# A change to a kernel

A Trainium2 kernel in raw Bass. Each change is traced through the code before it is run; then its result is given, and at the end why.

## The inputs

From the reference program:

~~~python
kernel_name = 'mk_flamingo_gated_d2_seqx_r8_606c4e'
~~~

The reference program's inputs, by name, type and shape:

~~~text
x: float32 [128, 64, 128]
ctx_1024: float32 [128, 64, 128]
mask_1x1xSxS2_ff0: float32 [1, 1, 64, 64]
mask_BxS2_bk1: bool [128, 64]
g_xattn: float32 [2]
g_ffn: float32 [2]
L0_xattn_Wq: float32 [128, 128]
L0_xattn_bq: float32 [128]
L0_xattn_Wk: float32 [128, 128]
L0_xattn_bk: float32 [128]
L0_xattn_Wv: float32 [128, 128]
L0_xattn_bv: float32 [128]
L0_xattn_Wo: float32 [128, 128]
L0_xattn_bo: float32 [128]
L0_ffn_router_w: float32 [8, 128]
L0_ffn_w_fc: float32 [8, 128, 512]
L0_ffn_b_fc: float32 [8, 512]
L0_ffn_w_proj: float32 [8, 512, 128]
L0_ffn_b_proj: float32 [8, 128]
L1_xattn_Wq: float32 [128, 128]
L1_xattn_bq: float32 [128]
L1_xattn_Wk: float32 [128, 128]
L1_xattn_bk: float32 [128]
L1_xattn_Wv: float32 [128, 128]
L1_xattn_bv: float32 [128]
L1_ffn_W1: float32 [512, 128]
L1_ffn_b1: float32 [512]
L1_ffn_W2: float32 [128, 512]
L1_ffn_b2: float32 [128]
~~~

## The kernel

This version passes the check below. Parts that the changes do not touch are left out, as marked.

~~~python
from contextlib import ExitStack
import concourse.bass as bass
from concourse import mybir
ALU = mybir.AluOpType
ACT = mybir.ActivationFunctionType
AX_X = mybir.AxisListType.X
F32 = mybir.dt.float32
F32R = mybir.dt.float32r
BF16 = mybir.dt.bfloat16
U8 = mybir.dt.uint8
U32 = mybir.dt.uint32
P = 128
BATCH, SEQ, DM = 128, 64, 128
NTOK = BATCH * SEQ
TILES = NTOK // P
QUAD = 4
SUPERS = TILES // QUAD
ST = QUAD * P
# ... lines 19 to 26 left out
def layer0_attention(nc, ctx, d, g, sb, sem):
# ... lines 28 to 31 left out
    qk_in, w_in, loaded, x_in = (g["layer0"][n] for n in ("qk_in", "w_in", "loaded", "x_in"))
    scales = g["layer0"]["scales"]
    stats, mean, rstd = g["stats"], g["mean"], g["rstd"]
    xn = sb("a_xn", [P, QUAD, DM], F32)
    xn_t = sb("a_xn_t", [P, ST], F32)
    ctx_t = sb("a_ctx_t", [P, 2, ST // SEQ, 2, SEQ], F32)
    qk = sb("a_qk", [P, 2, 2, ST], F32)
    parts = sb("a_parts", [P, 2, 2, 3, ST], BF16)
    stack = sb("a_stack", [P, 2, 2, GROUPS, ST], BF16)
    VALL = QUAD * 2 * VB
    vals = [sb(f"a_vals{u}", [P, VALL + SEQ], F32) for u in range(2)]
    probs = sb("a_probs", [P, 4, GROUPS, 2, SEQ], F32)
# ... lines 44 to 48 left out
    parked = nc.dram_tensor("a_parked", (2, 2, 3, P, ST), BF16, kind="Internal").ap()
    ps_s = [ctx.enter_context(nc.psum_tensor(f"a_ps_s{j}", [P, GROUPS, SEQ], F32)) for j in range(2)]
    ps_pt = [ctx.enter_context(nc.psum_tensor(f"a_ps_pt{j}", [P, 4, P], F32)) for j in range(2)]
    ps_1 = [ctx.enter_context(nc.psum_tensor(f"a_ps_1{j}", [P, ST], F32)) for j in range(2)]
    ps_o = ctx.enter_context(nc.psum_tensor("a_ps_o", [P, 2, 256], F32))
    ps_y = ctx.enter_context(nc.psum_tensor("a_ps_y", [P, 4, P], F32))
    held = sem("a_held")
    consts = sem("a_consts")
# ... lines 57 to 70 left out
    y_ps, x_out, stats_out = sem("a_y_ps"), sem("a_x_out"), sem("a_stats_out")
# ... lines 72 to 82 left out
    def hold(eng):
        eng.sem_inc(held, 1)
    def known(n):
        return isinstance(n, int)
# ... lines 87 to 128 left out
    def _(pool):
        for u in range(2):
            pool.memset(vals[u][:], 0.0).then_inc(consts, 1)
        pool.wait_ge(consts, 2)
        for u in range(2):
            for j in range(2):
                ones = vals[u][64 * j:64 * j + 64, 0:VALL].rearrange("p (n w) -> p n w", w=2 * VW)
                pool.memset(ones[:, :, VW * j + DH], 1.0).then_inc(consts, 1)
        pool.wait_ge(consts, 6)
        pool.wait_ge(w_in, 16 * 6)
        pool.tensor_scalar(mask[:], mask[:], FMAX, None, ALU.mult).then_inc(consts, 1)
        pool.tensor_scalar(bo[:], bo[:], tg[:, 0:1], None, ALU.mult).then_inc(consts, 1)
        pool.wait_ge(consts, 8)
        def step(s, u):
            if there(s + 1, SUPERS):
# ... lines 144 to 146 left out
                pool.tensor_tensor(xs, xs, bo[:].unsqueeze(1).broadcast_to([P, QUAD, DM]), ALU.add)\
                    .then_inc(bo_added, 1)
            n = s + 2
            for j in range(QUAD):
# ... lines 151 to 158 left out
                if there(t, TILES):
                    pool.wait_ge(top_ready, t + 1)
                    p = probs[:, j].rearrange("p g j k -> p (g j) k")
                    pool.tensor_tensor(p, p, top[:, j].unsqueeze(2).broadcast_to([P, HEADS, SEQ]),
# ... lines 163 to 165 left out
    def _(act):
        act.wait_ge(qk_in, 64)
        def step(s, u):
            n = s + 2
            for j in range(QUAD):
# ... lines 171 to 187 left out
                if there(n, SUPERS) and j == 0:
# ... lines 189 to 193 left out
                    act.activation(ctx_t[:, u], ps_1[1][:].rearrange("p (b k) -> p b k", k=SEQ).unsqueeze(2)
                                   .broadcast_to([P, ST // SEQ, 2, SEQ]), ACT.Copy).then_inc(ct_sb, 1)
# ... lines 196 to 204 left out
        sweep(act, step, lambda: scales_on_act(act, scales, 1))
    @block.tensor
    def _(pe):
        pe.wait_ge(qk_in, 64)
        def step(s, u):
            n, nv = s + 2, s + 1
            for j in range(QUAD):
# ... lines 212 to 222 left out
                if there(t, TILES):
# ... lines 224 to 228 left out
                    for gr in range(GROUPS):
                        for h in range(2):
                            for b in range(2):
                                at = slice(P * j + SEQ * b, P * j + SEQ * b + SEQ)
                                rows = slice(64 * h, 64 * h + 64)
                                mm = pe.matmul(ps_s[h][SEQ * b:SEQ * b + SEQ, gr, :],
# ... lines 235 to 237 left out
                if there(t - 3, TILES):
                    if later(t - 3, 1):
                        pe.wait_ge(x_out, t - 3)
# ... lines 241 to 261 left out
                if there(nv, SUPERS) and j == 2:
                    if not later(nv, 1):
                        pe.wait_ge(w_in, 16 * 6)
# ... lines 265 to 274 left out
                if there(t - 2, TILES):
# ... lines 276 to 280 left out
                    vv = vals[u if j >= 2 else 1 - u]
                    for gr in range(GROUPS):
# ... lines 283 to 285 left out
                        rhs = vv[:, c:c + 2 * VB].rearrange("p (b w) -> p b w", b=2)[:, :, 0:SEQ] if \
                            c + 2 * VB <= VALL + SEQ else None
                        if rhs is None:
                            rhs = vv[:, c - 2 * VB + VB + SEQ:c + VB + SEQ].rearrange(
                                "p (b w) -> p b w", b=2)[:, :, VB - SEQ:VB]
                        mm = pe.matmul(ps_o[:, :, 2 * VW * gr:2 * VW * gr + SEQ], probs_t[:, j % 2, gr, :],
# ... lines 292 to 298 left out
    def _(dve):
        def other_scales():
            for n, (first, end) in enumerate(X_LOADS):
                for t in range(max(first, FIRST), end):
                    if t == first:
                        dve.wait_ge(x_in[n], 16)
                    dve.bn_stats(stats[:, t], x_sb[:, t]).then_inc(scales["stats_out"], 1)
            scales_on_dve(dve, g, scales, 1, slice(FIRST, TILES))
            dve.wait_ge(scales["done"], 2)
            dve.wait_ge(consts, 8)
        def step(s, u):
            for j in range(QUAD):
                t = s * QUAD + j
                if there(t - 3, TILES):
# ... lines 313 to 315 left out
                    for b in range(2):
                        o = ps_o[SEQ * b:SEQ * b + SEQ, b, 0:VB].rearrange("p (h w) -> p h w", w=VW)
                        dve.reciprocal(rsum[SEQ * b:SEQ * b + SEQ, :], o[:, :, DH]).then_inc(rsum_ready, 1)
                    for b in range(2):
                        rows = slice(SEQ * b, SEQ * b + SEQ)
                        o = ps_o[rows, b, 0:VB].rearrange("p (h w) -> p h w", w=VW)
                        dve.wait_ge(rsum_ready, t * 2 - 5 + b)
                        dve.tensor_tensor(heads[rows], o[:, :, 0:DH],
                                          rsum[rows, :].unsqueeze(2).broadcast_to([SEQ, HEADS, DH]),
                                          ALU.mult).then_inc(o_sb, 1)
                if there(t - 4, TILES):
# ... lines 327 to 330 left out
                    dve.scalar_tensor_tensor(out=xs, in0=ps_y[:, 1, :], scalar=tg[:, 0:1], in1=xs,
                                             op0=ALU.mult, op1=ALU.add).then_inc(x_out, 1)
                    if j % 2:
                        for k in range(2):
                            dve.wait_ge(x_out, t - 4 + k)
                            tile = t - 5 + k
                            xs = x_sb[:, bass.ds(tile, 1), :].rearrange("p a c -> p (a c)")
                            dve.bn_stats(stats[:, bass.ds(tile, 1), :].rearrange("p a c -> p (a c)"), xs)\
                                .then_inc(stats_out, 1)
                n = s + 3
                if there(n, SUPERS) and j == 1:
                    if later(n, 1):
                        dve.wait_ge(xt_ps, n)
                    for k in range(QUAD):
                        tile = n * QUAD + k
                        xs = x_sb[:, bass.ds(tile, 1), :].rearrange("p a c -> p (a c)")
                        dve.tensor_scalar(xn[:, k, :], xs, mean[:, bass.ds(tile, 1)], rstd[:, bass.ds(tile, 1)],
                                          ALU.subtract, ALU.mult).then_inc(xn_ready, 1)
                nv = s + 1
                if there(nv, SUPERS) and j == 3:
                    if not later(nv, 1):
                        dve.wait_ge(consts, 6)
                        dve.wait_ge(w_in, 16 * 6)
                    for h in range(2):
                        dve.wait_ge(v_ps, nv * 2 + h + 1)
                        if later(nv, 2):
                            dve.wait_ge(o_ps, (nv - 1) * QUAD)
                        for r in range(2):
                            rows = slice(64 * r, 64 * r + 64)
                            out = vals[1 - u][rows, 4 * VB * h:4 * VB * h + 4 * VB].rearrange(
                                "p (n g w) -> p n g w", n=4, g=GROUPS)[:, :, :, VW * r:VW * r + DH]
                            src = ps_1[h][rows, :].rearrange("p (n g w) -> p n g w", n=4, g=GROUPS)
                            bias = bv[rows, :].rearrange("p (g w) -> p g w", g=GROUPS)
                            dve.tensor_tensor(out, src[:, :, :, DH * r:DH * r + DH],
                                              bias[:, :, DH * r:DH * r + DH].unsqueeze(1)
                                              .broadcast_to([64, 4, GROUPS, DH]), ALU.add).then_inc(v_sb, 1)
                if there(t, TILES):
                    dve.wait_ge(s_ps, t + 1)
                    if later(t, 4):
                        dve.wait_ge(pt_ps, t * 2 - 6)
                    for h in range(2):
                        dve.scalar_tensor_tensor(
                            out=probs[:, j, :, h, :], in0=ps_s[h][:], scalar=DH ** -0.5,
                            in1=mask[:].unsqueeze(1).broadcast_to([P, GROUPS, SEQ]),
                            op0=ALU.mult, op1=ALU.subtract).then_inc(s_sb, 1)
                    dve.wait_ge(s_sb, t * 2 + 2)
                    dve.tensor_reduce(top[:, j], probs[:, j].rearrange("p g j k -> p (g j) k"),
                                      AX_X, ALU.max).then_inc(top_ready, 1)
        sweep(dve, step, other_scales)
def sweep(eng, step, peeled=2):
    for s in range(-2, peeled):
        step(s, s % 2)
    with eng.Fori(0, (SUPERS - peeled - 2) // 2) as i:
        step(i * 2 + peeled, 0)
        step(i * 2 + peeled + 1, 1)
    for s in range(SUPERS - 2, SUPERS + 2):
        step(s, s % 2)
def there(n, count):
    return not isinstance(n, int) or 0 <= n < count
def later(n, least):
    return not isinstance(n, int) or n >= least
def row(x, tile):
    return x[:, bass.ds(tile, 1), :].rearrange("p a c -> p (a c)")
def layer1_attention(nc, ctx, d, g, sb, sem):
    x_sb, ident, tg = g["x_sb"], g["ident"], g["tanh_gates"]
    stats, mean, rstd = g["stats"], g["mean"], g["rstd"]
    scales = g["gather"]["scales"]
# ... lines 398 to 406 stand in the diff
    ntop = sb("c_ntop", [P, 2, QUAD], F32)
    probs = sb("c_probs", [P, 2, QUAD, P], F32)
    rsum = sb("c_rsum", [P, 2, QUAD], F32)
    gain = sb("c_gain", [P, 2, QUAD], F32)
    probs_t = sb("c_probs_t", [P, QUAD, P], F32)
    def bank(name):
# ... lines 413 to 419 stand in the diff
    pt_ps, pt_sb, o_ps, gain_step, x_out, stats_out = (
        sem(f"c_{n}") for n in ("pt_ps", "pt_sb", "o_ps", "gain_step", "x_out", "stats_out"))
    def hold(eng):
        eng.sem_inc(held, 1)
    block = ctx.enter_context(nc.Block())
    @block.sync
    def _(sp):
        def step(s, u):
            n = s + 2
            if there(n, SUPERS) and later(n, 1):
                sp.wait_ge(k_in, n * 16)
                hold(sp)
                if later(n, 2):
                    sp.wait_ge(s_ps, n - 1)
                    hold(sp)
                sp.dma_start(keys_t[:, u], g["keys_t"][:, bass.ds(n * ST, ST)]).then_inc(k_in, 16)
            n = s + 1
            if there(n, SUPERS) and later(n, 1):
                sp.wait_ge(v_in, n * 16)
                hold(sp)
                if later(n, 2):
                    sp.wait_ge(o_ps, n - 1)
                    hold(sp)
                sp.dma_start(vals[:, 1 - u], g["values"][:, bass.ds(n * QUAD, QUAD), :]).then_inc(v_in, 16)
        sweep(sp, step)
    @block.gpsimd
    def _(pool):
        def normalise(n):
            if later(n, 1):
                pool.wait_ge(xt_ps, n)
            if isinstance(n, int) and n == FIRST // QUAD:
                pool.wait_ge(scales["done"], 2)
            four = bass.ds(n * QUAD, QUAD)
            pool.tensor_tensor(xn[:], x_sb[:, four, :], mean[:, four].unsqueeze(2).broadcast_to([P, QUAD, DM]),
                               ALU.subtract).then_inc(x_less, 1)
            pool.wait_ge(x_less, n + 1)
            pool.tensor_tensor(xn[:], xn[:], rstd[:, four].unsqueeze(2).broadcast_to([P, QUAD, DM]),
# ... lines 457 to 471 stand in the diff
            if there(n, SUPERS):
                if later(n, 2):
                    pool.wait_ge(s_ps, n - 1)
                    hold(pool)
                pool.tensor_copy(term_k[0:1, u].rearrange("p t b k -> p (t b k)"),
                                 mask_u8[:, bass.ds(n, 1)].rearrange("p a k -> p (a k)")).then_inc(mask_ready, 1)
            if there(n, SUPERS) and (not isinstance(n, int) or n):
                normalise(n)
        sweep(pool, step)
    @block.scalar
    def _(act):
        act.wait_ge(w_in, 32)
        def step(s, u):
            if there(s - 1, SUPERS):
                act.wait_ge(pt_ps, s)
# ... lines 487 to 500 stand in the diff
                    act.activation(probs[:, u, k], ps_s[u][:, k], ACT.Exp, bias=ntop[:, u, k:k + 1],
                                   accum_out=rsum[:, u, k:k + 1]).then_inc(p_ready, 1)
            n = s + 2
            if there(n, SUPERS):
                act.wait_ge(xt_ps, n + 1)
                if later(n, 1):
                    act.wait_ge(q_ps, n)
                act.activation(xn_t[:], ps_x[:].rearrange("p a b -> p (a b)"), ACT.Copy).then_inc(xt_sb, 1)
        sweep(act, step)
        act.wait_ge(g["gather"]["wt_out"], 16)
# ... lines 511 to 517 stand in the diff
                if later(s - 1, 1):
                    pe.wait_ge(pt_sb, s - 1)
                for k in range(QUAD):
                    mm = pe.transpose(ps_pt[:, k], probs[:, 1 - u, k], ident[:])
                mm.then_inc(pt_ps, 1)
            n = s + 1
            if there(n, SUPERS):
                pe.wait_ge(xt_sb, n + 1)
                if later(n, 1):
                    pe.wait_ge(q_sb, n)
                pe.matmul(ps_q[:].rearrange("p a b -> p (a b)"), wq[:], xn_t[:], start=True, stop=True)\
                    .then_inc(q_ps, 1)
            if there(s - 1, SUPERS):
                pe.wait_ge(pt_sb, s)
                pe.wait_ge(v_in, s * 16)
                if later(s - 1, 2):
                    pe.wait_ge(x_out, s * 4 - 8)
                for k in range(QUAD):
                    mm = pe.matmul(ps_o[1 - u][:, k], probs_t[:, k], vals[:, 1 - u, k], start=True, stop=True)
                mm.then_inc(o_ps, 1)
            if there(n, SUPERS):
                pe.wait_ge(q_sb, n + 1)
                pe.wait_ge(k_in, n * 16 + 16)
                pe.wait_ge(mask_ready, n + 1)
                if later(n, 2):
                    pe.wait_ge(p_ready, n * 4 - 4)
                for k in range(QUAD):
                    tok = slice(P * k, P * k + P)
                    pe.matmul(ps_s[1 - u][:, k], q[:, tok], keys_t[:, 1 - u, tok], start=True, stop=False)
                    mm = pe.matmul(ps_s[1 - u][:, k], term_q[:],
                                   term_k[:, 1 - u, k].rearrange("p b k -> p (b k)"),
                                   start=False, stop=True)
                mm.then_inc(s_ps, 1)
            n = s + 2
            if there(n, SUPERS):
                pe.wait_ge(xn_ready, n + 1)
                if later(n, 1):
                    pe.wait_ge(xt_sb, n)
                for k in range(QUAD):
                    mm = pe.transpose(ps_x[:, k], xn[:, k], ident[:])
                mm.then_inc(xt_ps, 1)
        sweep(pe, step, peeled=4)
    @block.vector
    def _(dve):
        def step(s, u):
            if there(s - 1, SUPERS):
                dve.wait_ge(p_ready, s * 4)
                dve.reciprocal(gain[:, 1 - u], rsum[:, 1 - u]).then_inc(gain_step, 1)
                dve.wait_ge(gain_step, s * 2 - 1)
                dve.tensor_scalar(gain[:, 1 - u], gain[:, 1 - u], tg[:, 1:2], None, ALU.mult).then_inc(gain_step, 1)
            if there(s, SUPERS):
                dve.wait_ge(s_ps, s + 1)
                if later(s, 2):
                    dve.wait_ge(p_ready, s * 4 - 4)
                dve.tensor_reduce(ntop[:, u], ps_s[u][:], AX_X, ALU.max).then_inc(top_step, 1)
                dve.wait_ge(top_step, s + 1)
                dve.tensor_scalar(ntop[:, u], ntop[:, u], -1.0, None, ALU.mult).then_inc(top_ready, 1)
            p = s - 2
            if there(p, SUPERS):
                dve.wait_ge(gain_step, p * 2 + 2)
                dve.wait_ge(o_ps, p + 1)
                for k in range(QUAD):
                    xs = row(x_sb, p * QUAD + k)
                    dve.scalar_tensor_tensor(out=xs, in0=ps_o[u][:, k], scalar=gain[:, u, k:k + 1], in1=xs,
                                             op0=ALU.mult, op1=ALU.add).then_inc(x_out, 1)
                for k in range(QUAD):
                    dve.wait_ge(x_out, p * 4 + 1 + k)
# ... lines 585 to 595 left out
def layer1_ffn(nc, ctx, d, g, sb, sem):
    x_sb, ident, tg = g["x_sb"], g["ident"], g["tanh_gates"]
    mean, rstd = g["mean"], g["rstd"]
    hid = sb("d_hid", [P, SUPERS, CHUNKS, ST], F32)
# ... lines 600 to 612 left out
    xqt = sb("d_xqt", [P, 2, ST], BF16)
    hq = sb("d_hq", [P, 2, CHUNKS, ST], BF16)
    def qscale(dve, q, amax, namin, step, at):
        def then(ins, wait=True):
# ... lines 617 to 623 left out
        then(dve.tensor_tensor(q[:, 0:1], amax, namin, ALU.add))
        then(dve.tensor_scalar(q[:, 0:1], q[:, 0:1], 1.0 / 255.0, 1e-8, ALU.mult, ALU.max))
        then(dve.reciprocal(q[:, 1:2], q[:, 0:1]))
        then(dve.tensor_scalar(q[:, 2:3], namin, q[:, 1:2], MAGIC, ALU.mult, ALU.add))
        then(dve.tensor_scalar(q[:, 3:4], q[:, 2:3], MAGIC, QMIN, ALU.subtract, ALU.add))
        then(dve.tensor_scalar(q[:, 4:5], q[:, 3:4], QMIN, QMAX, ALU.max, ALU.min))
        then(dve.tensor_scalar(q[:, 5:6], q[:, 4:5], -1.0, QMIN, ALU.mult, ALU.add), wait=False)
        then(dve.tensor_scalar(q[:, 6:7], q[:, 4:5], -1.0, QMAX + MAGIC, ALU.mult, ALU.add), wait=False)
        then(dve.tensor_scalar(q[:, 8:9], q[:, 4:5], -1.0, QMIN + MAGIC, ALU.mult, ALU.add))
# ... lines 633 to 638 left out
    names = ("w_in", "held", "b2_ready", "ext", "peak_ready", "peaks_ready", "step", "x_scale",
             "n_ready", "xt_ready", "xq_ready", "xt_ps", "xt_sb", "h_ps", "h_sb", "hpeak_ready", "hp_ready", "hps_ready",
             "h_scale", "x_less", "b2_added", "t_ready", "c_ready", "hq_ready", "y_ps", "x_out", "stored")
    (w_in, held, b2_ready, ext_ready, peak_ready, peaks_ready, qstep, x_scale,
     n_ready, xt_ready, xq_ready, xt_ps, xt_sb, h_ps, h_sb, hpeak_ready, hp_ready, hps_ready,
     h_scale, x_less, b2_added, t_ready, c_ready, hq_ready, y_ps, x_out, stored) = (sem("d_" + n) for n in names)
    def hold(eng):
        eng.sem_inc(held, 1)
    out_view = d["out"].rearrange("(a b) s c -> (b s) a c", b=2)
    flat_x = x_sb[:].rearrange("p t c -> p (t c)")
    def tokens(s):
        return flat_x[:, bass.ds(s * ST, ST)]
    block = ctx.enter_context(nc.Block())
    @block.sync
    def _(sp):
        sp.dma_start(wqt[:], g["ffn_weights"]).then_inc(w_in, 16)
        sp.dma_start(b1[:], d["L1_ffn_b1"].rearrange("(a p) -> p a", p=P), allow_slow_non_contiguous=True).then_inc(w_in, 16)
        sp.dma_start(b2[:], d["L1_ffn_b2"].partition_broadcast(P)).then_inc(w_in, 16)
        with sp.Fori(0, SUPERS) as s:
            sp.wait_ge(x_out, s + 1)
# ... lines 659 to 663 left out
    def _(pool):
        pool.wait_ge(peak_ready, 2)
        pool.partition_all_reduce(peaks[:], peak[:], P, bass.bass_isa.ReduceOp.max).then_inc(peaks_ready, 1)
        pool.wait_ge(w_in, 48)
        pool.tensor_scalar(b2[:], b2[:], tg[:, 3:4], None, ALU.mult).then_inc(b2_ready, 1)
        pool.wait_ge(b2_ready, 1)
        def step(s, u):
            n = s + 2
            if there(n, SUPERS):
# ... lines 673 to 680 left out
                pool.tensor_tensor(x_sb[:, four, :], x_sb[:, four, :], b2[:].unsqueeze(1).broadcast_to([P, QUAD, DM]),
                                   ALU.add).then_inc(b2_added, 1)
# ... lines 683 to 686 left out
    def _(act):
        act.wait_ge(w_in, 48)
# ... lines 689 to 714 left out
    def _(pe):
        pe.wait_ge(w_in, 48)
# ... lines 717 to 733 left out
        def second(s, u):
            pe.wait_ge(hq_ready, s + 1)
            if later(s, 2):
                pe.wait_ge(x_out, s - 1)
# ... lines 738 to 748 left out
    def _(dve):
# ... lines 750 to 760 left out
        at = qscale(dve, qs[0], peaks[:, 0:1], peaks[:, 1:2], qstep, 0)
# ... lines 762 to 781 left out
        at = qscale(dve, qs[1], hps[:, 0:1], hps[:, 1:2], qstep, at)
# ... lines 783 to 797 left out
        def finish(s, u):
            dve.wait_ge(y_ps, s + 1)
            dve.wait_ge(b2_added, s + 1)
            dve.scalar_tensor_tensor(out=tokens(s), in0=ps_y[u][:].rearrange("p a b -> p (a b)"), scalar=outscale[:, 1:2],
                                     in1=tokens(s), op0=ALU.mult, op1=ALU.add).then_inc(x_out, 1)
# ... lines 803 to 812 left out
EXPERTS = 8
RT = ST
REGION = NTOK + RT
# ... lines 816 to 819 left out
def mixture(nc, ctx, d, g, sb, sem):
# ... lines 821 to 826 left out
    g["keys_t"] = nc.dram_tensor("m_keys_t", (P, NTOK), F32, kind="Internal").ap()
# ... lines 828 to 832 left out
def route(nc, ctx, d, g, sem, tokens_to, wall, ball, tables, ends):
    x_sb, ident, tg, mean, rstd = g["x_sb"], g["ident"], g["tanh_gates"], g["mean"], g["rstd"]
    def sb(name, shape, dt):
        return ctx.enter_context(nc.sbuf_tensor(name, shape, dt))
# ... lines 837 to 845 left out
    TE = [P, CT, EXPERTS]
    logits, work, first, second = (sb(f"r_{n}", TE, F32) for n in ("logits", "work", "first", "second"))
# ... lines 848 to 854 left out
    before = sb("r_before", [P, P], BF16)
# ... lines 856 to 860 left out
    end = sb("r_end", [P, EXPERTS], F32)
# ... lines 862 to 875 left out
    ctx_t = sb("r_ctx_t", [P, ST], F32)
    keys_t = sb("r_keys_t", [P, 2, ST], F32)
# ... lines 878 to 886 left out
    names = ("w_in", "b_in", "xn_ready", "xt_ps", "xt_sb", "copied", "l_ps", "l_sb", "rwt_ps", "rwt_sb", "bias_ps",
             "bias_sb", "hi", "lo", "consts", "step", "diff", "ratio", "chosen", "cn_ps", "ends_ready", "tables_ready",
             "ids", "place_ready", "sent", "padded", "held", "kv_in",
             "ctx_in", "ct_ps", "ct_sb", "k_ps", "k_sb", "v_ps", "v_raw", "v_sb", "kv_out")
    (w_in, b_in, xn_ready, xt_ps, xt_sb, copied, l_ps, l_sb, rwt_ps, rwt_sb, bias_ps,
     bias_sb, hi_done, lo_done, consts, step_done, diff, ratio, chosen_ready, cn_ps, ends_ready, tables_ready,
     ids, place_ready, sent, padded, held, kv_in,
     ctx_ready, ct_ps, ct_sb, k_ps, k_sb, v_ps, v_raw, v_sb, kv_out) = (sem("r_" + n) for n in names)
    raw_in = [sem(f"r_raw_in{u}") for u in range(2)]
    def hold(eng):
        eng.sem_inc(held, 1)
    def padding(eng, n, first):
        for columns, src in ((slice(0, DM), zeros[:].unsqueeze(1).broadcast_to([P, RT // P, DM])),
                             (slice(DM, RW), pad[:, n])):
            eng.dma_start(tokens_to[bass.ds(first, RT), columns].rearrange("(p r) w -> p r w", p=P), src)\
                .then_inc(padded, 16)
    def padding_of(eng, e):
        end = eng.value_load(ends[0:1, e:e + 1], min_val=e * REGION, max_val=e * REGION + NTOK)
        padding(eng, SPARE + e, end)
# ... lines 906 to 913 left out
    with nc.Block() as block:
        @block.sync
        def _(sp):
            sp.dma_start(rw[:], d["L0_ffn_router_w"]).then_inc(w_in, 16)
# ... lines 918 to 928 left out
            def store_keys_values(n, u):
# ... lines 930 to 934 left out
                sp.dma_start(g["keys_t"][:, bass.ds(n * ST, ST)], keys_t[:, u]).then_inc(kv_out, 16)
# ... lines 936 to 945 left out
            sp.wait_ge(consts, 6)
# ... lines 947 to 960 left out
        def _(pool):
            pool.memset(before[:], 1.0).then_inc(consts, 1)
            pool.memset(ones[:], 1.0).then_inc(consts, 1)
            pool.memset(pad[:], 0.0).then_inc(consts, 1)
            pool.memset(zeros[:], 0.0).then_inc(consts, 1)
            pool.wait_ge(consts, 4)
            pool.affine_select(out=before[:], in_=before[:], compare_op=ALU.is_gt, fill=0.0, base=0,
                               pattern=[[1, P]], channel_multiplier=-1).then_inc(consts, 1)
            pool.iota(pad[:, :, :, 0], pattern=[[RT, PADDED], [1, RT // P]], base=2 * NTOK, channel_multiplier=RT // P,
                      allow_small_or_imprecise_dtypes=True).then_inc(consts, 1)
            pool.iota(order[:], pattern=[[0, CT], [-1, EXPERTS]], base=EXPERTS, channel_multiplier=0,
                      allow_small_or_imprecise_dtypes=True).then_inc(consts, 1)
            pool.iota(tnum[:], pattern=[[1, ETILES]], base=0, channel_multiplier=0,
                      allow_small_or_imprecise_dtypes=True).then_inc(consts, 1)
            pool.iota(base[:], pattern=[[REGION, EXPERTS]], base=0, channel_multiplier=0,
                      allow_small_or_imprecise_dtypes=True).then_inc(consts, 1)
# ... lines 977 to 991 left out
        def _(act):
# ... lines 993 to 1009 left out
            def step(c, u):
                n = c + 1
                def keys(half):
# ... lines 1013 to 1020 left out
                    act.activation(keys_t[:, half], ps_k[:].rearrange("p a b -> p (a b)"), ACT.Identity,
# ... lines 1022 to 1051 left out
        def _(pe):
            pe.wait_ge(w_in, 16)
# ... lines 1054 to 1058 left out
            pe.wait_ge(consts, 5)
# ... lines 1060 to 1107 left out
        def _(dve):
# ... lines 1109 to 1111 left out
            def step(c, u):
# ... lines 1113 to 1121 left out
                def values_of(half):
# ... lines 1123 to 1126 left out
                    dve.tensor_tensor(values[:, half], ps_v[half][:], bv[:].unsqueeze(1).broadcast_to([P, QUAD, DM]),
                                      ALU.add).then_inc(v_raw, 1)
                if isinstance(c, int) and c == NCH:
# ... lines 1130 to 1144 left out
                for k, (src, hot) in enumerate(((logits, first), (work, second))):
# ... lines 1146 to 1150 left out
                    if k == 0:
                        then(dve.scalar_tensor_tensor(out=work[:], in0=first[:], scalar=-FMAX, in1=logits[:],
                                                      op0=ALU.mult, op1=ALU.add))
                then(dve.tensor_tensor(chosen[:], first[:], second[:], ALU.add))
# ... lines 1155 to 1163 left out
                then(dve.tensor_tensor_scan(upto[:].rearrange("p e t -> p (e t)"), resets[:].rearrange("p e t -> p (e t)"),
                                            total[:].rearrange("p e t -> p (e t)"), 0.0, ALU.mult, ALU.add))
                then(dve.tensor_tensor(upto[:], upto[:], wide_e(end[:]), ALU.add))
                then(dve.tensor_copy(end[:], upto[:, :, CT - 1]))
                then(dve.tensor_tensor(upto[:], upto[:], total[:], ALU.subtract))
                then(dve.tensor_tensor(work[:], counts[0], upto[:].rearrange("p e t -> p t e"), ALU.add))
                dve.wait_ge(ratio, c + 1)
                hold(dve)
                then(dve.tensor_scalar(gate[:, 0], gate[:, 1], 1.0, None, ALU.add))
# ... lines 1173 to 1175 left out
                for k, hot in enumerate((first, second)):
                    then(dve.tensor_copy(rows[:, bass.ds(c * CT, CT), k, DM + 1], gate[:, k]))
                    then(dve.tensor_tensor(hot[:], hot[:], work[:], ALU.mult))
                    then(dve.tensor_reduce(place[:, k], hot[:], AX_X, ALU.add))
# ... lines 1180 to 1187 left out
            dve.wait_ge(consts, 9)
            dve.wait_ge(ids, 4)
            dve.wait_ge(kv_in, 64)
            dve.memset(resets[:], 1.0).then_inc(consts, 1)
            dve.wait_ge(consts, 10)
            dve.memset(resets[:, :, 0], 0.0).then_inc(consts, 1)
            dve.tensor_copy(end[:], base[:]).then_inc(consts, 1)
            dve.wait_ge(consts, 12)
# ... lines 1196 to 1202 left out
            dve.tensor_copy(ends[:], end[0:1, :]).then_inc(ends_ready, 1)
            then(dve.tensor_tensor(count[:], end[:], base[:], ALU.subtract))
            then(dve.tensor_scalar(ntile[:], count[:], 1.0 / RT, (RT - 1.0) / RT - 0.5 + 0.5 / RT, ALU.mult, ALU.add))
            then(dve.tensor_scalar(ntile[:], ntile[:], MAGIC, MAGIC, ALU.add, ALU.subtract))
            then(dve.memset(skip[:], 1.0))
            then(dve.tensor_tensor_scan(tile_end[:], skip[:], ntile[:], 0.0, ALU.mult, ALU.add))
            then(dve.tensor_scalar(skip[:], ntile[:], -float(RT), float(REGION), ALU.mult, ALU.add))
            then(dve.tensor_scalar(trow[:], tnum[:], float(RT), None, ALU.mult))
            then(dve.memset(texp[:], 0.0))
            for e in range(EXPERTS):
                then(dve.tensor_scalar(past[:], tnum[:], tile_end[:, e:e + 1], None, ALU.is_ge))
                then(dve.scalar_tensor_tensor(out=trow[:], in0=past[:], scalar=skip[:, e:e + 1], in1=trow[:],
                                              op0=ALU.mult, op1=ALU.add))
                then(dve.tensor_tensor(texp[:], texp[:], past[:], ALU.add))
# ... lines 1217 to 1219 left out
def experts(nc, ctx, d, g, sem, tokens_to, results, wall, ball, tables):
    ident = g["ident"]
    def sb(name, shape, dt):
        return ctx.enter_context(nc.sbuf_tensor(name, shape, dt))
# ... lines 1224 to 1241 left out
    names = ("held", "up_in", "down_in", "rows_in", "xt_ps", "xt_hi", "xt_lo", "h_ps", "h_sb", "h_hi", "h_lo", "h_used",
             "meta_ready", "yt_sb", "yr_ps", "to_ready", "y_sb")
    (held, up_in, down_in, r_in, xt_ps, xt_hi, xt_lo, h_ps, h_sb, h_hi, h_lo, h_used,
     meta_ready, yt_sb, yr_ps, to_ready, y_sb) = (sem("e_" + n) for n in names)
    sent = [sem(f"e_sent{v}") for v in range(2)]
    def hold(eng):
        eng.sem_inc(held, 1)
# ... lines 1249 to 1257 left out
    with nc.Block() as block:
        @block.sync
        def _(sp):
            def step(t, u):
                n = t + 3
                if there(n, ETILES):
# ... lines 1264 to 1271 left out
                    first = sp.value_load(tables[0:1, 0, bass.ds(n, 1)], min_val=0,
                                          max_val=EXPERTS * REGION + (SPARE - 1) * RT)
                    sp.dma_start(rows_in[:, 1 - u], tokens_to[bass.ds(first, RT), :]
# ... lines 1275 to 1394 left out
                    if there(n, ETILES):
                        up(c)
                    if there(t, ETILES):
                        down(c)
                    if c == 0:
                        if there(m, ETILES):
                            pe.wait_ge(r_in, m * 16 + 16)
                            if later(m, 1):
                                pe.wait_ge(xt_lo, m)
                            for r in range(NR):
                                mm = pe.transpose(ps_x[:, r], rows_in[:, u, r, 0:DM], ident[:])
                            mm.then_inc(xt_ps, 1)
                        if there(t - 1, ETILES):
                            pe.wait_ge(yt_sb, t)
                            if later(t - 1, 1):
                                pe.wait_ge(y_sb, t * 4 - 4)
                            for r in range(NR):
                                mm = pe.transpose(ps_r[:, r], yt[:, P * r:P * r + P], ident[:])
                            mm.then_inc(yr_ps, 1)
            tiles(pe, step)
        @block.vector
        def _(dve):
            def step(t, u):
                n, m = t + 1, t + 2
                def split(c):
                    dve.wait_ge(h_sb, n * 4 + c + 1)
                    if later(n, 1):
                        dve.wait_ge(h_used, t * 4 + c + 1)
                    dve.tensor_copy(hp[:, c, 0], h[:, c % 2]).then_inc(h_hi, 1)
                    dve.wait_ge(h_hi, n * 4 + c + 1)
                    dve.tensor_tensor(hp[:, c, 1], h[:, c % 2], hp[:, c, 0].bitcast(F32),
                                      ALU.subtract).then_inc(h_lo, 1)
                if there(n, ETILES):
                    split(0)
                if there(m, ETILES):
                    dve.wait_ge(r_in, m * 16 + 16)
                    hold(dve)
                    dve.tensor_copy(to_all[:, bass.ds(m, 1)].rearrange("p a r -> p (a r)"), rows_in[:, u, :, DM])\
                        .then_inc(meta_ready, 1)
                    dve.tensor_copy(weight[:, bass.ds(m, 1)].rearrange("p a r -> p (a r)"),
                                    rows_in[:, u, :, DM + 1]).then_inc(meta_ready, 1)
                    dve.wait_ge(xt_hi, m + 1)
                    if later(m, 2):
                        dve.wait_ge(h_ps, m * 4 - 4)
                    dve.tensor_tensor(xt[:, u, 1], ps_x[:].rearrange("p r t -> p (r t)"),
                                      xt[:, u, 0].bitcast(F32), ALU.subtract).then_inc(xt_lo, 1)
                if there(n, ETILES):
                    split(1)
                    split(2)
                    split(3)
            tiles(dve, step)
TWO_LOADS = ((0, 1), (1, 2), (2, 3), (3, 6), (6, 9), (9, 12), (12, 14), (14, 16))
def gather(nc, ctx, d, g, sb, sem):
    x_sb, stats, ident, wscale = g["x_sb"], g["stats"], g["ident"], g["wscale"]
    two = sb("f_two", [P, SUPERS, QUAD, 2, DM], F32)
    w = sb("f_w", [P, 2, CHUNKS, P], F32)
    wt = sb("f_wt", [P, 2, CHUNKS, P], BF16)
    wpeak = sb("f_wpeak", [P, 2], F32)
    wpeaks = sb("f_wpeaks", [P, 2], F32)
# ... lines 1454 to 1460 stand in the diff
    scales = scale_buffers(sb, sem, "mid")
    ps_w = [ctx.enter_context(nc.psum_tensor(f"f_ps_w{n}", [P, CHUNKS, P], F32)) for n in range(2)]
    view = g["results"][0:2 * NTOK, :].rearrange("(t p k) c -> p t k c", p=P, k=2)
    wt_dram = g["ffn_weights"] = nc.dram_tensor("f_wt_dram", (P, 2, CHUNKS, P), BF16, kind="Internal").ap()
# ... lines 1465 to 1472 stand in the diff
        pool.tensor_tensor(two[:, four, :, 0], two[:, four, :, 0], two[:, four, :, 1], ALU.add).then_inc(added, 1)
# ... lines 1474 to 1480 stand in the diff
        dve.wait_ge(x_out, n + 1)
        for t in range(first * QUAD, end * QUAD):
            dve.bn_stats(stats[:, t], x_sb[:, t]).then_inc(scales["stats_out"], 1)
# ... lines 1484 to 1490 stand in the diff
            add_to_x(dve, n)
            if n > FIRST_LOADS:
                row_stats(dve, n - 1)
        row_stats(dve, len(TWO_LOADS) - 1)
        scales_on_dve(dve, g, scales, 1, slice(FIRST, TILES))
    g["gather"] = {"other_sums": other_sums, "other_rows": other_rows, "scales": scales, "wt_out": wt_out}
    block = ctx.enter_context(nc.Block())
    @block.sync
    def _(sp):
        sp.dma_start(w[:, 0], d["L1_ffn_W1"].rearrange("(a p) c -> p a c", p=P)).then_inc(w_in, 16)
        sp.dma_start(w[:, 1], d["L1_ffn_W2"].rearrange("c (a p) -> c a p", p=P)).then_inc(w_in, 16)
        for n, (first, end) in enumerate(TWO_LOADS):
            if n == FIRST_LOADS:
                sp.dma_start(early["wq"][:], d["L1_xattn_Wq"]).then_inc(early["w_in"], 16)
                sp.dma_start(early["bq"][:], d["L1_xattn_bq"].rearrange("(p a) -> p a", a=1)).then_inc(early["w_in"], 16)
                sp.dma_start(early["mask_u8"][:], d["mask_BxS2_bk1"].rearrange("(a s b) k -> a s (b k)", a=1, s=SUPERS))\
                    .then_inc(early["m_in"], 16)
                sp.dma_start(early["keys_t"][:, 0], g["keys_t"][:, 0:ST]).then_inc(early["k_in"], 16)
                sp.dma_start(early["vals"][:, 0], g["values"][:, 0:QUAD, :]).then_inc(early["v_in"], 16)
            sp.dma_start(two[:, first:end].rearrange("p s t k c -> p (s t) k c"), view[:, QUAD * first:QUAD * end])\
                .then_inc(two_in[n], 16)
    @block.gpsimd
# ... lines 1513 to 1518 stand in the diff
            sum_two(pool, n)
    @block.scalar
    def _(act):
        act.wait_ge(consts, 2)
        for n in range(2):
            act.wait_ge(scaled, 2)
            act.activation(w[:, n], w[:, n], ACT.Identity, scale=winv[:, n:n + 1], bias=magic[:, 0:1]).then_inc(w_ready, 1)
        scales_on_act(act, scales, 0)
        for n in range(2):
            act.wait_ge(wt_ps, n + 1)
            act.activation(wt[:, n], ps_w[n][:], ACT.Identity, bias=magic[:, 1:2]).then_inc(wt_sb, 1)
        act.wait_ge(wt_sb, 2)
        act.dma_start(wt_dram, wt[:]).then_inc(wt_out, 16)
    @block.tensor
    def _(pe):
        for n in range(2):
            pe.wait_ge(clamped, n + 1)
            for c in range(CHUNKS):
                mm = pe.transpose(ps_w[n][:, c], w[:, n, c], ident[:])
            mm.then_inc(wt_ps, 1)
    @block.vector
    def _(dve):
        dve.wait_ge(w_in, 32)
        for n in range(2):
            dve.tensor_reduce(wpeak[:, n:n + 1], w[:, n].rearrange("p a b -> p (a b)"), AX_X, ALU.max,
                              apply_absolute_value=True).then_inc(wpeak_ready, 1)
        dve.wait_ge(wpeaks_ready, 1)
        dve.tensor_scalar(wscale[:], wpeaks[:], 1.0 / 127.0, 1e-8, ALU.mult, ALU.max).then_inc(scaled, 1)
        dve.wait_ge(scaled, 1)
        dve.reciprocal(winv[:], wscale[:]).then_inc(scaled, 1)
        for n in range(FIRST_LOADS):
            add_to_x(dve, n)
            if n:
                row_stats(dve, n - 1)
        row_stats(dve, FIRST_LOADS - 1)
        scales_on_dve(dve, g, scales, 0, slice(0, FIRST))
        for n in range(2):
            dve.wait_ge(w_ready, n + 1)
            dve.tensor_scalar(w[:, n], w[:, n], MAGIC - 127.0, MAGIC + 127.0, ALU.max, ALU.min).then_inc(clamped, 1)
FIRST = 3 * QUAD
X_LOADS = [(t, t + QUAD) for t in range(0, FIRST, QUAD)] + [(t, t + 13) for t in range(FIRST, TILES, 13)]
def setup(nc, ctx, d, g, sb, sem):
    x_sb, stats, ident, tg = g["x_sb"], g["stats"], g["ident"], g["tanh_gates"]
    w = g["layer0"] = {n: sb(f"a_{n}", [P, DM], F32) for n in ("wq", "wk", "wv", "wo", "bv", "bo")}
    w.update({n: sb(f"a_{n}", [P, 1], F32) for n in ("bq", "bk")})
    w["mask"] = sb("a_mask", [P, SEQ], F32)
    w["ctx_in"] = sb("a_ctx_in", [P, 2, QUAD, DM], F32)
    w.update({n: sem(f"a_{n}") for n in ("qk_in", "w_in", "loaded")})
    x_in = w["x_in"] = [sem(f"x_in{n}") for n in range(len(X_LOADS))]
    scales = w["scales"] = scale_buffers(sb, sem, "first")
    gates_in, ident_step, gates_ready = sem("gates_in"), sem("ident_step"), sem("gates_ready")
    x_view = d["x"].rearrange("(a b) s c -> (b s) a c", b=2)
    ctx_view = d["ctx_1024"].rearrange("(a b) s c -> (b s) a c", b=2)
    block = ctx.enter_context(nc.Block())
    @block.sync
    def _(sp):
        def load_x(n):
            first, end = X_LOADS[n]
            sp.dma_start(x_sb[:, first:end, :], x_view[:, first:end, :]).then_inc(x_in[n], 16)
# ... lines 1578 to 1586 left out
        for n in "vo":
            sp.dma_start(w["w" + n][:], d["L0_xattn_W" + n]).then_inc(w["w_in"], 16)
            sp.dma_start(w["b" + n][:], d["L0_xattn_b" + n].partition_broadcast(P)).then_inc(w["w_in"], 16)
        for b in range(2):
            sp.dma_start(w["mask"][SEQ * b:SEQ * b + SEQ, :],
                         d["mask_1x1xSxS2_ff0"].rearrange("a b q k -> (a b q) k")).then_inc(w["w_in"], 16)
# ... lines 1593 to 1601 left out
    def _(act):
        scales_on_act(act, scales, 0)
# ... lines 1604 to 1606 left out
    def _(dve):
        for n in range(FIRST // QUAD):
            dve.wait_ge(x_in[n], 16)
            for t in range(*X_LOADS[n]):
                dve.bn_stats(stats[:, t], x_sb[:, t]).then_inc(scales["stats_out"], 1)
        scales_on_dve(dve, g, scales, 0, slice(0, FIRST))
def scale_buffers(sb, sem, name):
    room = {n: sb(f"ln_{n}_{name}", [P, TILES], F32) for n in ("diff", "var")}
    room.update({n: sem(f"ln_{n}_{name}") for n in ("stats_out", "step", "var_ready", "std_ready", "done")})
    return room
def scales_on_dve(dve, g, room, nth, tiles):
# ... lines 1618 to 1622 left out
    dve.tensor_tensor(mean, stats[:, :, 1], stats[:, :, 4], ALU.add).then_inc(step, 1)
    dve.tensor_tensor(diff, stats[:, :, 1], stats[:, :, 4], ALU.subtract).then_inc(step, 1)
    dve.tensor_tensor(var, stats[:, :, 2], stats[:, :, 5], ALU.add).then_inc(step, 1)
# ... lines 1626 to 1630 left out
    dve.tensor_scalar(var, var, 1.0 / DM, LN_EPS, ALU.mult, ALU.add).then_inc(step, 1)
    dve.wait_ge(step, nth * 6 + 6)
    dve.scalar_tensor_tensor(out=var, in0=diff, scalar=0.25, in1=var,
                             op0=ALU.mult, op1=ALU.add).then_inc(room["var_ready"], 1)
    dve.wait_ge(room["std_ready"], nth + 1)
    dve.reciprocal(rstd, var).then_inc(room["done"], 1)
def scales_on_act(act, room, nth, tiles=None):
    tiles = tiles or (slice(0, FIRST), slice(FIRST, TILES))[nth]
    act.wait_ge(room["var_ready"], nth + 1)
    act.activation(room["var"][:, tiles], room["var"][:, tiles], ACT.Sqrt).then_inc(room["std_ready"], 1)
def layernorm_scales(nc, ctx, d, g, sb, sem):
# ... lines 1642 to 1649 left out
    def _(act):
        scales_on_act(act, room, 0, every)
# ... lines 1652 to 1675 left out
                def sb(name, shape, dt):
                    return shared.enter_context(nc.sbuf_tensor(name, shape, dt))
                def sem(name):
                    group_sems.append(nc.alloc_semaphore(name=name))
                    return group_sems[-1]
# ... lines 1681 to 1691 left out
def kernel(**inputs):
# ... lines 1693 to 1702 left out
    d["out"] = nc.dram_tensor("out_dram", (BATCH, SEQ, DM), F32, kind="ExternalOutput").ap()
# ... lines 1704 to 1706 left out
~~~

## The check

Each version is built for the chip and then run in the instruction-level simulator with its race detector on. The run must end, and the outputs must be finite and agree with the reference within bounds. A version can fail by a data race, a semaphore race, a deadlock, NaN or inf, wrong values, a read of memory that it has not written, or a refusal by the build. The simulator fills memory that was never written with NaN and refuses most reads of bytes that still belong to an earlier tile.

## Change 1, to the kernel above

~~~diff
--- before.py
+++ after.py
@@ -398,9 +398,7 @@
     early = g["layer1"]
     wq, bq, mask_u8, keys_t, vals = (early[n] for n in ("wq", "bq", "mask_u8", "keys_t", "vals"))
     w_in, m_in, k_in, v_in = (early[n] for n in ("w_in", "m_in", "k_in", "v_in"))
-    TERMS = 65
-    term_k = sb("c_term_k", [TERMS, 2, QUAD, 2, SEQ], BF16)
-    term_q = sb("c_term_q", [TERMS, P], BF16)
+    term_k, term_q, terms = (early[n] for n in ("term_k", "term_q", "terms"))
     xn = sb("c_xn", [P, QUAD, DM], F32)
     xn_t = sb("c_xn_t", [P, ST], F32)
     q = sb("c_q", [P, ST], F32)
@@ -413,7 +411,7 @@
         return ctx.enter_context(nc.psum_tensor(name, [P, QUAD, P], F32))
     ps_x, ps_q, ps_pt = (bank(f"c_ps_{n}") for n in ("x", "q", "pt"))
     ps_s, ps_o = ([bank(f"c_ps_{n}{u}") for u in range(2)] for n in "so")
-    held, terms, mask_ready = (sem(f"c_{n}") for n in ("held", "terms", "mask_ready"))
+    held, mask_ready = (sem(f"c_{n}") for n in ("held", "mask_ready"))
     x_less, xn_ready, xt_ps, xt_sb = (sem(f"c_{n}") for n in ("x_less", "xn_ready", "xt_ps", "xt_sb"))
     q_ps, q_sb = (sem(f"c_{n}") for n in ("q_ps", "q_sb"))
     s_ps, top_step, top_ready, p_ready = (sem(f"c_{n}") for n in ("s_ps", "top_step", "top_ready", "p_ready"))
@@ -457,15 +455,6 @@
                                ALU.mult).then_inc(xn_ready, 1)
         normalise(0)
         g["gather"]["other_sums"](pool)
-        pool.memset(term_k[:], 0.0).then_inc(terms, 1)
-        pool.memset(term_q[:], 0.0).then_inc(terms, 1)
-        pool.wait_ge(terms, 2)
-        for u in range(2):
-            pool.memset(term_k[32:33, u, :, 1, :], -1e30).then_inc(terms, 1)
-            pool.memset(term_k[64:65, u, :, 0, :], -1e30).then_inc(terms, 1)
-        pool.memset(term_q[0:1, :], 1.0).then_inc(terms, 1)
-        pool.memset(term_q[32:33, 0:SEQ], 1.0).then_inc(terms, 1)
-        pool.memset(term_q[64:65, SEQ:P], 1.0).then_inc(terms, 1)
         pool.wait_ge(m_in, 16)
         def step(s, u):
             n = s + 2
@@ -487,14 +476,14 @@
                 if later(s - 1, 1):
                     act.wait_ge(o_ps, s - 1)
                 act.activation(probs_t[:], ps_pt[:], ACT.Copy).then_inc(pt_sb, 1)
+            if isinstance(s, int) and s == 0:
+                scales_on_act(act, scales, 1)
             n = s + 1
             if there(n, SUPERS):
                 act.wait_ge(q_ps, n + 1)
                 if later(n, 1):
                     act.wait_ge(s_ps, n)
                 act.activation(q[:], ps_q[:].rearrange("p a b -> p (a b)"), ACT.Identity, bias=bq[:, 0:1]).then_inc(q_sb, 1)
-            if isinstance(s, int) and s == 0:
-                scales_on_act(act, scales, 1)
             if there(s, SUPERS):
                 act.wait_ge(top_ready, s + 1)
                 for k in range(QUAD):
@@ -511,7 +500,6 @@
     @block.tensor
     def _(pe):
         pe.wait_ge(w_in, 32)
-        pe.wait_ge(terms, 9)
         def step(s, u):
             if there(s - 1, SUPERS):
                 pe.wait_ge(p_ready, s * 4)
@@ -1454,7 +1442,7 @@
     winv = sb("f_winv", [P, 2], F32)
     magic = sb("f_magic", [P, 2], F32)
     two_in = [sem(f"f_two_in{n}") for n in range(len(TWO_LOADS))]
-    added, x_out = sem("f_added"), sem("f_x_out")
+    added, summed, x_out = sem("f_added"), sem("f_summed"), sem("f_x_out")
     w_in, consts, wpeak_ready, wpeaks_ready, scaled, w_ready, clamped, wt_ps, wt_sb, wt_out = (
         sem("f_" + n) for n in ("w_in", "consts", "wpeak_ready", "wpeaks_ready", "scaled", "w_ready", "clamped",
                                 "wt_ps", "wt_sb", "wt_out"))
@@ -1465,8 +1453,9 @@
     early = g["layer1"] = {
         "wq": sb("c_wq", [P, DM], F32), "bq": sb("c_bq", [P, 1], F32),
         "mask_u8": sb("c_mask_u8", [1, SUPERS, ST], U8),
-        "keys_t": sb("c_keys_t", [P, 2, ST], F32), "vals": sb("c_vals", [P, 2, QUAD, DM], F32)}
-    early.update({n: sem(f"c_{n}") for n in ("w_in", "m_in", "k_in", "v_in")})
+        "keys_t": sb("c_keys_t", [P, 2, ST], F32), "vals": sb("c_vals", [P, 2, QUAD, DM], F32),
+        "term_k": sb("c_term_k", [65, 2, QUAD, 2, SEQ], BF16), "term_q": sb("c_term_q", [65, P], BF16)}
+    early.update({n: sem(f"c_{n}") for n in ("w_in", "m_in", "k_in", "v_in", "terms")})
     def sum_two(pool, n):
         four = slice(*TWO_LOADS[n])
         pool.wait_ge(two_in[n], 16)
@@ -1474,7 +1463,13 @@
     def add_to_x(dve, n):
         first, end = TWO_LOADS[n]
         xs = x_sb[:, first * QUAD:end * QUAD, :].rearrange("p (s t) c -> p s t c", t=QUAD)
-        dve.wait_ge(added, n + 1)
+        if n == FIRST_LOADS:
+            dve.wait_ge(two_in[n], 16)
+            dve.tensor_tensor(two[:, first:end, :, 0], two[:, first:end, :, 0], two[:, first:end, :, 1], ALU.add)\
+                .then_inc(summed, 1)
+            dve.wait_ge(summed, 1)
+        else:
+            dve.wait_ge(added, n + 1 if n < FIRST_LOADS else n)
         dve.tensor_tensor(xs, xs, two[:, first:end, :, 0], ALU.add).then_inc(x_out, 1)
     def row_stats(dve, n):
         first, end = TWO_LOADS[n]
@@ -1484,7 +1479,7 @@
     FIRST_LOADS = FIRST // QUAD
     assert TWO_LOADS[FIRST_LOADS][0] == FIRST_LOADS
     def other_sums(pool):
-        for n in range(FIRST_LOADS, len(TWO_LOADS)):
+        for n in range(FIRST_LOADS + 1, len(TWO_LOADS)):
             sum_two(pool, n)
     def other_rows(dve):
         for n in range(FIRST_LOADS, len(TWO_LOADS)):
@@ -1513,6 +1508,18 @@
     def _(pool):
         pool.memset(magic[:, 0:1], MAGIC).then_inc(consts, 1)
         pool.memset(magic[:, 1:2], -MAGIC).then_inc(consts, 1)
+        pool.wait_ge(consts, 2)
+        term_k, term_q, terms = early["term_k"], early["term_q"], early["terms"]
+        pool.memset(term_k[:], 0.0).then_inc(terms, 1)
+        pool.memset(term_q[:], 0.0).then_inc(terms, 1)
+        pool.wait_ge(terms, 2)
+        for u in range(2):
+            pool.memset(term_k[32:33, u, :, 1, :], -1e30).then_inc(terms, 1)
+            pool.memset(term_k[64:65, u, :, 0, :], -1e30).then_inc(terms, 1)
+        pool.memset(term_q[0:1, :], 1.0).then_inc(terms, 1)
+        pool.memset(term_q[32:33, 0:SEQ], 1.0).then_inc(terms, 1)
+        pool.memset(term_q[64:65, SEQ:P], 1.0).then_inc(terms, 1)
+        pool.wait_ge(terms, 9)
         pool.wait_ge(wpeak_ready, 2)
         pool.partition_all_reduce(wpeaks[:], wpeak[:], P, bass.bass_isa.ReduceOp.max).then_inc(wpeaks_ready, 1)
         for n in range(FIRST_LOADS):
~~~

### Trace

1. Hunks in order.
- Hunk 1: layer 1 takes `term_k`, `term_q`, `terms` from `early` instead of allocating them.
- Hunk 2: `terms` leaves the layer-1 semaphores; `held`, `mask_ready` stay.
- Hunk 3: nine memsets and `wait_ge(terms, 2)` leave layer 1's Pool code.
- Hunk 4: `scales_on_act(act, scales, 1)` moves ahead of the q activation at s=0.
- Hunk 5: PE loses `wait_ge(terms, 9)`.
- Hunk 6: new semaphore `summed`.
- Hunk 7: `early` allocates `term_k` [65,2,4,2,64] BF16, `term_q` [65,128] BF16 and `c_terms`.
- Hunk 8: at n=3 DVE sums the two halves of `two[:, 3:6]`; the `added` thresholds change.
- Hunk 9: `other_sums` starts at n=4.
- Hunk 10: gather's Pool does the memsets, with waits on `consts` 2, `terms` 2 and `terms` 9.

2. Names. Layer 1 looks up `"term_k", "term_q", "terms"`; the dict supplies the first two and `early.update({... "terms"})` the third. `TERMS` is gone, and 65 is now a literal. Any use of `TERMS` in left-out lines cannot be seen; no printed line uses it. `add_to_x` uses `FIRST_LOADS`, assigned later in `gather`, but the function is called only after that assignment, so the closure resolves. `summed` is bound before `add_to_x` is defined.

3. Shapes and lifetime. `term_k` takes 2·4·2·64·2 = 2048 bytes and `term_q` 256 bytes per partition, as before. Like `keys_t`, they come from gather's `sb` and are used by layer 1, so the lifetime that serves `early["keys_t"]` serves them. The memsets sit on partitions 0, 32 and 64, all SBUF, legal for Pool. The allocation moves earlier, with no growth where gather and layer 1 are live together.

4. Count on `terms`. Two full memsets give 2. The u loop gives 2·2 = 4, making 6, and three on `term_q` give 9. `pool.wait_ge(terms, 2)` can be met only by the first two, since the other seven are issued after it. The skill's GPSIMD Engine Reference says consecutive Pool instructions do not order the Q7 cores. Here the zeroing and the row writes are separated by the wait of 2, and the row writes are mutually disjoint: `term_k` rows 32 and 64, `term_q` rows 0, 32 and 64. The wait of 9 is then reachable.

5. Does PE read the terms unordered, now that `pe.wait_ge(terms, 9)` is gone? The first reader is PE at s=-1, n=0: `pe.wait_ge(mask_ready, n + 1)`, that is 1, before the matmul on `term_q[:]` and `term_k[:, 1 - u, k]`. The increment to 1 comes from Pool's `tensor_copy(term_k[0:1, u]...)` at s=-2. On Pool's queue that instruction comes after gather's `pool.wait_ge(terms, 9)`, which observed completion of all nine memsets. So `mask_ready` ≥ 1 implies all nine are done, and the removed wait is carried by another edge. The same wait orders the row-0 copy after the zeroing of row 0. In the middle, s=4, the n=5 matmul waits for `mask_ready` 6, a later value of the same chain.

6. Who might still use those bytes when gather's Pool writes them? Gather already writes `magic` and loads `w`, `keys_t` into fresh allocations in the same stage. The preceding printed stage, `experts`, runs inside `with nc.Block() as block`. The group code between them is left out; nothing printed puts an earlier user beside the new memsets.

7. `consts` in gather: the two magic memsets give 2; ACT waits for 2 and Pool now also does. Pool's next dependency, `wpeak_ready` 2, comes from DVE after `w_in` 32. DVE's `wait_ge(wpeaks_ready, 1)` needs Pool, which needs only its own memsets first. No cycle forms.

8. `added` values. Pool's gather loop does n=0,1,2, giving 1,2,3; DVE waits n+1 = 1,2,3. `other_sums` now does n=4,5,6,7, giving 4,5,6,7. DVE's threshold is `n` for n>3: 4,5,6,7. Each matches, first to last. Could the wait of 4 be met by some other sum? Only Pool increments `added`, in loop order, and the fourth increment belongs to n=4. Completion order of Pool's instructions is the same question the old code posed at threshold n+1; the skill describes the Pool queue as strict FIFO, and each instruction's completion joins all eight cores.

9. The new DVE sum at n=3. `dve.wait_ge(two_in[n], 16)`: the semaphore `two_in[3]` has one DMA of 16, so 16 means all data landed, as the DMA page states. Output and in0 are the same elements, in1 the other k half: an exact elementwise overlap, with shape [P,3,4,128] for all three. Both SBUF inputs start at partition 0, so the quadrant hang does not apply. `summed` reaches 1 and DVE waits for it before reading `two[..., 0]`. VectorE: DVE Perf Modes warns that a same-engine read after write needs such a wait; `dve.wait_ge(summed, 1)` supplies it.

10. Does Pool still touch `two[:, 3:6]`? `range(FIRST_LOADS + 1, len(TWO_LOADS))` starts at 4, rows 6:9. Regions are disjoint. The `x_out` count stays one per `add_to_x`: 4 after n=3, and `row_stats(3)` waits for n+1 = 4. At the end n=7 gives 8, awaited by `row_stats(7)`. DVE's x_sb write covers tiles 12 to 23; Pool's `normalise(0..2)` reads tiles 0 to 11. `normalise(3)` waits for `scales["done"]` 2, which follows DVE's whole `other_rows`.

11. The moved `scales_on_act`. Could it deadlock? ACT at s=0 now waits `var_ready` 2 before producing `q_sb` 2. `var_ready` 2 comes from DVE in `other_rows`, whose call is in left-out lines. What bounds it: ACT's `probs` for s=0 already came after this call, and DVE at s=1 waits `p_ready` 4, so DVE must call `other_rows` before that wait. Up to there DVE waits only for `s_ps` 1.

12. Is `s_ps` 1 independent of `q_sb` 2? PE at s=-1 needs `q_sb` 1 (ACT s=-1), `k_in` 16 and `mask_ready` 1 (Pool s=-2, after `other_sums`). PE waits for `q_sb` 2 only at s=0, after `s_ps` 1. Pool's `other_sums` needs only `two_in` loads and follows `normalise(0)`, which precedes every s=0 step. DVE's `other_rows` needs `two_in[3]`, `added` 4 to 7 and its own `x_out`. None needs `q_sb` 2. ACT proceeds once DVE publishes, then DVE's `std_ready` 2 is met.

13. ACT data effects of the move: Sqrt works on the `var` slice 12 onward, q on `ps_q`; disjoint. `q` is still rewritten only after `s_ps` ≥ 1, and PE rewrites `ps_q` only after `q_sb`.

14. Weighing: the riskiest new access is PE's first read of `term_k`/`term_q` without its own wait, closed by `pe.wait_ge(mask_ready, n + 1)` together with Pool's earlier `pool.wait_ge(terms, 9)`. Second is DVE's in-place sum, closed by `dve.wait_ge(summed, 1)`. The unseen position of `other_rows` leaves little room. The forecast is a pass.

Verdict before the run: it passes the check (chance of passing: 90 in 100).

### Result

The version passed the check.

## Why change 1 passed

A near version failed with a data race:

~~~text
RaceCondition: Serialization hazard (Pool instruction with Q7 core 0 writing SBUF partitions 32-47 then Pool instruction with Q7 core 2 writing SBUF partitions 32-47): the earlier instruction is Pool instruction #472 and engine Pool is only synchronized with Pool instructions through #466 when the current instruction issues; two Q7 cores both reading, or both writing, the same 16 SBUF partitions at the same time can corrupt data and hang the Pool engine (seen on trn2 hardware). Make the Pool engine wait for the earlier instruction's completion before it issues the current one.
Earlier instruction:
[cut]
~~~

From that version to this one:

~~~diff
--- before.py
+++ after.py
@@ -1507,4 +1507,7 @@
     @block.gpsimd
     def _(pool):
+        pool.memset(magic[:, 0:1], MAGIC).then_inc(consts, 1)
+        pool.memset(magic[:, 1:2], -MAGIC).then_inc(consts, 1)
+        pool.wait_ge(consts, 2)
         term_k, term_q, terms = early["term_k"], early["term_q"], early["terms"]
         pool.memset(term_k[:], 0.0).then_inc(terms, 1)
@@ -1517,6 +1520,5 @@
         pool.memset(term_q[32:33, 0:SEQ], 1.0).then_inc(terms, 1)
         pool.memset(term_q[64:65, SEQ:P], 1.0).then_inc(terms, 1)
-        pool.memset(magic[:, 0:1], MAGIC).then_inc(consts, 1)
-        pool.memset(magic[:, 1:2], -MAGIC).then_inc(consts, 1)
+        pool.wait_ge(terms, 9)
         pool.wait_ge(wpeak_ready, 2)
         pool.partition_all_reduce(wpeaks[:], wpeak[:], P, bass.bass_isa.ReduceOp.max).then_inc(wpeaks_ready, 1)
~~~

The fragile place is gather's Pool sequence, where memsets on short partition ranges stand near full-width instructions. In a Pool compute instruction the Q7 cores count from the operand's start partition. `pool.memset(term_q[32:33, 0:SEQ], 1.0)` therefore gives partitions 32-47 to core 0, while `magic[:, 0:1]`, starting at 0, gives them to core 2. The rule comes from the message: two cores may not both read, or both write, the same 16 partitions at once, even in different bytes.

The near version issued the `magic` memsets directly after the `term_q` row memsets, with no wait. Its message names core 0 then core 2 writing 32-47. The pair is likely a memset at partition 32 (#472 likely the one on `term_q`) followed by the first `magic` memset.

Here `magic` is written first, followed by `pool.wait_ge(consts, 2)`. The memsets of `term_k[:]` and `term_q[:]`, which start at partition 0 and cover 65 partitions, are completed by `pool.wait_ge(terms, 2)` before the row memsets. `pool.wait_ge(terms, 9)` completes all row memsets before the full-width `partition_all_reduce`. Dropping either new wait alone was not run.

In the kernel before the change the row memsets stood in layer 1. The next full-width Pool work there, `normalise(1)`, waited for `xt_ps` 1, which PE raised only after `pe.wait_ge(terms, 9)`.

On a chip. No chip run of this version is shown, and a pass in the simulator leaves that open.

The trace in hindsight. The forecast was right. Step 5 decided the data side: `mask_ready` 1 follows `pool.wait_ge(terms, 9)`, so PE's first read is ordered. The counts of 9 on `terms` and 4 to 7 on `added` recount correctly.

The core-against-core hazard was never tested. Step 4 stopped at disjoint bytes, and step 14 ranked PE's read as riskiest; the run of the near version puts the danger between neighbouring Pool instructions.

False, step 11: "Up to there DVE waits only for `s_ps` 1"; at s=0 DVE also waits for `top_step` 1, its own increment, so no cycle follows. Step 11 also rests on the left-out call of `other_rows`, and step 6 on left-out group code. The pass settles both doubts for the simulator only.

To carry over. When Pool instructions on a short range starting at partition 32 or 64 move next to full-width ones, map each to Q7 cores from its start partition and find the completion wait between them, even where their bytes are disjoint.
